# Block-0 start-up: bilinear evacuation split between VectorE and ScalarE, feature bundles 2–4 landed in the idle staging buffer, one weight load per group

A Trainium2 kernel in raw Bass, reviewed for correctness before it was run.

## The reference

~~~python
import numpy as np
import jax
import jax.numpy as jnp
def _softmax(x, axis=-1):
    return jax.nn.softmax(x, axis=axis)
def _gelu(x):
    return jax.nn.gelu(x, approximate=True)
def _silu(x):
    return jax.nn.silu(x)
def _sigmoid(x):
    return jax.nn.sigmoid(x)
def _layernorm(x, axis=-1, eps=1e-05):
    m = jnp.mean(x, axis=axis, keepdims=True)
    v = jnp.var(x, axis=axis, keepdims=True)
    return (x - m) / jnp.sqrt(v + eps)
def _scatter_add(tgt, idx, src, axis=0):
    return tgt.at[idx].add(src)
def _segment_sum(src, seg, n):
    return jax.ops.segment_sum(src, seg, n)
kernel_name = 'mk_rec_standalone_d1_rec_r8_f1486a'
def setup_inputs(seed: int=0):
    np.random.seed(seed)
    _w = jnp.asarray
    def _rec_inputs():
        import jax
        import jax.numpy as jnp
        _rk = jax.random.key(seed)
        r_feature = -0.0002422 + 0.999987 * jax.random.normal(jax.random.fold_in(_rk, 1), (2048, 200, 64), jnp.float32)
        return r_feature
    r_feature = _rec_inputs()
    def _L0_rec_setup():
        import jax, jax.numpy as jnp
        import numpy as np
        B, F, E = (256, 200, 64)
        key = jax.random.key(seed)
        k1, k2 = jax.random.split(key)
        feature = jax.random.normal(k1, (B, F, E), dtype=jnp.float32)
        weight = 0.01 * jax.random.normal(k2, (F, E, E), dtype=jnp.float32)
        return {'feature': feature, 'weight': weight}
    _L0_rec_all = _L0_rec_setup()
    _L0_rec_in = {k: v for k, v in _L0_rec_all.items() if k in ('weight',)}
    del _L0_rec_all
    return {'r_feature': r_feature, 'L0_rec_weight': _L0_rec_in['weight']}
def reference(r_feature, L0_rec_weight):
    import jax
    import jax.numpy as jnp
    def _L0_rec_ref(feature, weight):
        import jax, jax.numpy as jnp
        import numpy as np
        B, F, E = (256, 200, 64)
        bilinear = jnp.einsum('bie,ied->bid', feature, weight)
        out = jnp.einsum('bid,bjd->bij', bilinear, feature)
        return out
    y = _L0_rec_ref(r_feature, L0_rec_weight)
    return y
_drawn_inputs = setup_inputs
def setup_inputs(seed=0):
    import zlib
    import numpy as np
    out = dict(_drawn_inputs(seed))
    spreads = {}
    factors = {}
    for name, (base, spread) in spreads.items():
        noise = np.random.default_rng([zlib.crc32(name.encode()), seed]).standard_normal(out[name].shape)
        drawn = base * np.exp(spread * noise) if base else spread * noise
        out[name] = jnp.asarray(drawn.astype(out[name].dtype))
    for name, factor in factors.items():
        out[name] = (out[name] * factor).astype(out[name].dtype)
    return out
~~~

## The kernel before

This version passed the check below.

~~~python
from contextlib import ExitStack
import concourse.bass as bass
from concourse import mybir
from concourse.alu_op_type import AluOpType as ALU
F32 = mybir.dt.float32
def feature_interaction(nc, feature, weight, out):
    B, F, E = feature.shape
    NB = 128
    BLOCKS = B // NB
    FH = F // 2
    C = 4
    R = 4
    LINES = FH // C
    GROUPS = [8] * (FH // 8) + [FH % 8]
    NG = len(GROUPS)
    QUADS = NB // R
    PB = 2
    SETS_B = NB // PB
    XSLOTS = 2
    TILES = 4
    OSLOTS = 10
    WSLOTS = 4
    FA = FH // 16 * 16
    APART = 4
    TOP = FA + APART * (FH - FA - 1) + 1
    BUNDLES = [range(2 * v, 2 * v + 2) for v in range(NG // 2 - 1)] + [range(NG // 2 * 2 - 2, NG)]
    NV = len(BUNDLES)
    XPAIRS = max(sum(GROUPS[u] for u in bundle) for bundle in BUNDLES)
    assert 2 * E == 128 and B % NB == 0 and FH % 8 == C and R == 2 * PB
    assert PB * F <= 512 and OSLOTS % 2 == 0 and TOP <= NB
    feature_v = feature.rearrange("b f e -> b (f e)")
    weight_v = weight.rearrange("(m h) e d -> h e m d", h=2)
    out_v = out.rearrange("b (m h) j -> m b (h j)", h=2)
    transposed_at = {3: 0, 9: 1, 19: 2, 29: 3, 40: 4, 50: 5}
    weighed_at = {9: 0, 19: 1, 29: 2, 40: 3, 50: 4, 59: 5}
    assert sorted(transposed_at.values()) == sorted(weighed_at.values()) == list(range(NV))
    assert all(s // 2 + WSLOTS - 1 >= min(2 * BUNDLES[v][-1] + 1, LINES - 1) for s, v in transposed_at.items())
    assert all(PB * (s + 1) >= (8 * BUNDLES[v][-1] + 8 if v + 1 < NV else TOP) for s, v in weighed_at.items())
    uses = []
    for u in BUNDLES[0]:
        uses.append(("transposes", u))
    for v in range(NV):
        if v + 1 < NV:
            uses += [("transposes", u) for u in BUNDLES[v + 1]]
        uses += [("bilinear", u) for u in BUNDLES[v]]
    for n in range(BLOCKS):
        for s in range(SETS_B):
            uses.append(("scores", n * SETS_B + s))
            if n + 1 < BLOCKS and s in transposed_at:
                uses += [("transposes", (n + 1) * NG + u) for u in BUNDLES[transposed_at[s]]]
            if n + 1 < BLOCKS and s in weighed_at:
                uses += [("bilinear", (n + 1) * NG + u) for u in BUNDLES[weighed_at[s]]]
    turn = {use: k for k, use in enumerate(uses)}
    ctx = ExitStack()
    with ctx:
        def sbuf(name, shape):
            return ctx.enter_context(nc.sbuf_tensor(name, shape, F32))
        def sem(name):
            return ctx.enter_context(nc.semaphore(name))
        w = sbuf("w", [128, FH, E])
        ident = sbuf("ident", [128, 128])
        x = sbuf("x", [128, XSLOTS, 2 * E * XPAIRS])
        xt = sbuf("xt", [128, QUADS, QUADS, C, R])
        bl = sbuf("bl", [128, NB, NB])
        win = sbuf("win", [128, WSLOTS, R, F + 1])
        staging = sbuf("staging", [TOP, OSLOTS, PB, 2, F])
        ps = [ctx.enter_context(nc.psum_tensor(f"ps{q}", [128, 2, 512], F32)) for q in range(TILES)]
        w_loaded = [sem(f"w_loaded{i}") for i in range(NG)]
        x_loaded = [sem(f"x_loaded{i}") for i in range(XSLOTS)]
        ident_zero = sem("ident_zero")
        ident_ready = sem("ident_ready")
        transposed = sem("transposed")
        xt_stored = sem("xt_stored")
        bilinear_done = sem("bilinear_done")
        bl_stored = sem("bl_stored")
        own_filled = sem("own_filled")
        win_filled = sem("win_filled")
        scores_done = sem("scores_done")
        staged_act = sem("staged_act")
        staged_dve = sem("staged_dve")
        out_written = [sem(f"out_written{i}") for i in range(OSLOTS)]
        rest_written = [sem(f"rest_written{i}") for i in range(OSLOTS // 2)]
        margin_zero = sem("margin_zero")
        block = ctx.enter_context(nc.Block())
        def tile_of(what, at):
            return ps[turn[what, at] % TILES]
        def transpose_tile(n, u):
            cells = tile_of("transposes", n * NG + u)[:].rearrange("p l (k c r) -> p l k c r", c=C, r=R)
            return cells[:, 0:GROUPS[u] // C]
        def bilinear_tile(n, u):
            return tile_of("bilinear", n * NG + u)
        def line_of_xt(n, t):
            return xt[:, t, :, :, :] if n % 2 == 0 else xt[:, :, t, :, :]
        def group_of_xt(n, u):
            lines = slice(2 * u, 2 * u + GROUPS[u] // C)
            if n % 2 == 0:
                return xt[:, lines].rearrange("p l k c r -> p k l (c r)")
            return xt[:, :, lines].rearrange("p k l c r -> p k l (c r)")
        def quad_of_xt(n, k):
            return xt[:, 0:LINES, k, :, :] if n % 2 == 0 else xt[:, k, 0:LINES, :, :]
        def places_of(u):
            return slice(8 * u, 8 * u + GROUPS[u]) if 8 * u < FA else slice(FA, TOP, APART)
        def group_of_bl(n, u):
            return bl[:, places_of(u), :] if n % 2 == 0 else bl[:, :, places_of(u)]
        def row_of_bl(n, b):
            return bl[:, b, 0:TOP] if n % 2 else bl[:, 0:TOP, b]
        def staged_by_dve(s):
            return s % 3 == 2
        def wait_staged(engine, s):
            by_dve = (s + 1) // 3
            if staged_by_dve(s):
                engine.wait_ge(staged_dve, by_dve)
            else:
                engine.wait_ge(staged_act, s + 1 - by_dve)
        def wait_tile(engine, what, at):
            k = turn[what, at] - TILES
            if k < 0:
                return
            before, then = uses[k]
            if before == "transposes":
                engine.wait_ge(xt_stored, then + 1)
            elif before == "bilinear":
                engine.wait_ge(bl_stored, then + 1)
            else:
                wait_staged(engine, then)
        @block.sync
        def _(sp):
            def load_x(at):
                n, v = at // NV, at % NV
                if at >= XSLOTS:
                    before = at - XSLOTS
                    sp.wait_ge(transposed, before // NV * NG + BUNDLES[before % NV][-1] + 1)
                first, size = 16 * E * BUNDLES[v][0], 2 * E * sum(GROUPS[u] for u in BUNDLES[v])
                sp.dma_start(x[:, at % XSLOTS, 0:size],
                             feature_v[n * NB:(n + 1) * NB, first:first + size]
                             ).then_inc(x_loaded[at % XSLOTS], 16)
            def load_w(u):
                ms = slice(8 * u, 8 * u + GROUPS[u])
                for h in range(2):
                    sp.dma_start(w[64 * h:64 * h + 64, ms, :], weight_v[h, :, ms, :]).then_inc(w_loaded[u], 16)
            def store(s):
                slot = s % OSLOTS
                wait_staged(sp, s)
                sp.dma_start(out_v[0:FA, PB * s:PB * (s + 1), :], staging[0:FA, slot]
                             ).then_inc(out_written[slot], 16)
            for v in range(NV + XSLOTS):
                load_x(v)
                if v < NV:
                    for u in BUNDLES[v]:
                        load_w(u)
            for n in range(BLOCKS):
                for s in range(SETS_B):
                    store(n * SETS_B + s)
                    if s - 2 in transposed_at:
                        at = (n + 1) * NV + transposed_at[s - 2] + XSLOTS
                        if at < BLOCKS * NV:
                            load_x(at)
            for slot in range(OSLOTS):
                uses = (BLOCKS * SETS_B - slot + OSLOTS - 1) // OSLOTS
                sp.wait_ge(out_written[slot], 16 * uses)
                if slot % 2:
                    sp.wait_ge(rest_written[slot // 2], 16 * uses)
        @block.gpsimd
        def _(pool):
            nc.gpsimd.memset(ident[:], 0.0).then_inc(ident_zero, 1)
            pool.wait_ge(ident_zero, 1)
            nc.gpsimd.affine_select(out=ident[:], in_=ident[:], compare_op=ALU.not_equal, fill=1.0,
                                    base=0, pattern=[[-1, 128]], channel_multiplier=1
                                    ).then_inc(ident_ready, 1)
            def store_rest(s):
                slot = s % OSLOTS
                wait_staged(pool, s - 1)
                wait_staged(pool, s)
                nc.gpsimd.dma_start(out_v[FA:FH, PB * (s - 1):PB * (s + 1), :],
                                    staging[FA:TOP:APART, slot - 1:slot + 1].rearrange("p s b h j -> p (s b) (h j)")
                                    ).then_inc(rest_written[slot // 2], 16)
            for s in range(1, BLOCKS * SETS_B, 2):
                store_rest(s)
        @block.tensor
        def _(pe):
            def transposes(n, u):
                v = min(u // 2, NV - 1)
                at = n * NV + v
                if u == BUNDLES[v][0]:
                    pe.wait_ge(x_loaded[at % XSLOTS], 16 * (at // XSLOTS + 1))
                wait_tile(pe, "transposes", n * NG + u)
                for c in range(GROUPS[u]):
                    m = 8 * (u - BUNDLES[v][0]) + c
                    last = nc.tensor.transpose(transpose_tile(n, u)[:, c // C, :, c % C, :],
                                               x[:, at % XSLOTS, 2 * E * m:2 * E * (m + 1)], ident[:])
                last.then_inc(transposed, 1)
            def bilinear(n, u):
                pe.wait_ge(xt_stored, n * NG + u + 1)
                if n == 0:
                    pe.wait_ge(w_loaded[u], 32)
                wait_tile(pe, "bilinear", n * NG + u)
                for c in range(GROUPS[u]):
                    m = 8 * u + c
                    for h in range(2):
                        last = nc.tensor.matmul(bilinear_tile(n, u)[64 * h:64 * h + 64, c // 4, NB * (c % 4):NB * (c % 4 + 1)],
                                                w[64 * h:64 * h + 64, m, :],
                                                line_of_xt(n, m // C)[64 * h:64 * h + 64, :, m % C, :],
                                                start=True, stop=True)
                last.then_inc(bilinear_done, 1)
            def scores(n, k, i):
                s = n * SETS_B + 2 * k + i
                if k == 0 and i == 0:
                    pe.wait_ge(bl_stored, (n + 1) * NG)
                if i == 0:
                    pe.wait_ge(win_filled, n * QUADS + k + 1)
                tile = tile_of("scores", s)
                wait_tile(pe, "scores", s)
                for b in range(PB):
                    for h in range(2):
                        last = nc.tensor.matmul(tile[0:TOP, h, F * b:F * (b + 1)],
                                                row_of_bl(n, R * k + PB * i + b)[64 * h:64 * h + 64],
                                                win[64 * h:64 * h + 64, (n * QUADS + k) % WSLOTS, PB * i + b,
                                                    1 - h:1 - h + F],
                                                start=True, stop=True)
                last.then_inc(scores_done, 1)
            pe.wait_ge(ident_ready, 1)
            for u in BUNDLES[0]:
                transposes(0, u)
            for v in range(NV):
                if v + 1 < NV:
                    for u in BUNDLES[v + 1]:
                        transposes(0, u)
                for u in BUNDLES[v]:
                    bilinear(0, u)
            for n in range(BLOCKS):
                for s in range(SETS_B):
                    scores(n, s // 2, s % 2)
                    if n + 1 < BLOCKS and s in transposed_at:
                        for u in BUNDLES[transposed_at[s]]:
                            transposes(n + 1, u)
                    if n + 1 < BLOCKS and s in weighed_at:
                        for u in BUNDLES[weighed_at[s]]:
                            bilinear(n + 1, u)
        def stage(engine, copy, staged, s):
            slot = s % OSLOTS
            engine.wait_ge(scores_done, s + 1)
            used = s // OSLOTS
            if used:
                engine.wait_ge(out_written[slot], 16 * used)
                engine.wait_ge(rest_written[slot // 2], 16 * used)
            copy(staging[:, slot, :, :, :].rearrange("p b h j -> p h b j"),
                 tile_of("scores", s)[0:TOP, :, 0:PB * F].rearrange("p h (b j) -> p h b j", j=F)
                 ).then_inc(staged, 1)
        @block.scalar
        def _(act):
            def store_xt(n, u):
                act.wait_ge(transposed, n * NG + u + 1)
                lines = GROUPS[u] // C
                if n:
                    act.wait_ge(bilinear_done, n * NG)
                    act.wait_ge(own_filled, (n - 1) * QUADS + 2 * u + lines)
                nc.scalar.copy(group_of_xt(n, u), transpose_tile(n, u).rearrange("p l k c r -> p k l (c r)")
                               ).then_inc(xt_stored, 1)
            def store_bl(n, u):
                act.wait_ge(bilinear_done, n * NG + u + 1)
                if n:
                    after = 8 * u + GROUPS[u] if 8 * u < FA else TOP
                    act.wait_ge(scores_done, (n - 1) * SETS_B + (after + PB - 1) // PB)
                cells = "p (c b) -> p c b" if n % 2 == 0 else "p (c b) -> p b c"
                weighed = bilinear_tile(n, u)[:].rearrange("p a c -> p (a c)")[:, 0:NB * GROUPS[u]]
                nc.scalar.copy(group_of_bl(n, u), weighed.rearrange(cells, b=NB)).then_inc(bl_stored, 1)
            act.wait_ge(margin_zero, 3)
            for u in BUNDLES[0]:
                store_xt(0, u)
            for v in range(NV):
                if v + 1 < NV:
                    for u in BUNDLES[v + 1]:
                        store_xt(0, u)
                for u in BUNDLES[v]:
                    store_bl(0, u)
            for n in range(BLOCKS):
                for s in range(SETS_B):
                    if not staged_by_dve(n * SETS_B + s):
                        stage(act, nc.scalar.copy, staged_act, n * SETS_B + s)
                    if n + 1 < BLOCKS and s in transposed_at:
                        for u in BUNDLES[transposed_at[s]]:
                            store_xt(n + 1, u)
                    if n + 1 < BLOCKS and s in weighed_at:
                        for u in BUNDLES[weighed_at[s]]:
                            store_bl(n + 1, u)
        @block.vector
        def _(dve):
            def fill_own(q):
                n, k = q // QUADS, q % QUADS
                if k == 0:
                    dve.wait_ge(xt_stored, (n + 1) * NG)
                if q >= WSLOTS:
                    dve.wait_ge(scores_done, 2 * (q - WSLOTS) + 2)
                nc.vector.tensor_copy(win[:, q % WSLOTS, :, 1:F + 1:2].rearrange("p r (g c) -> p r g c", c=C),
                                      quad_of_xt(n, k).rearrange("p g c r -> p r g c")
                                      ).then_inc(own_filled, 1)
            def fill_other(q):
                dve.wait_ge(own_filled, q + 1)
                slot = q % WSLOTS
                nc.vector.tensor_copy(win[64:128, slot, :, 0:F:2], win[0:64, slot, :, 1:F + 1:2])
                nc.vector.tensor_copy(win[0:64, slot, :, 2:F + 1:2], win[64:128, slot, :, 1:F + 1:2]
                                      ).then_inc(win_filled, 1)
            nc.vector.memset(bl[:, FA:TOP, :], 0.0).then_inc(margin_zero, 1)
            nc.vector.memset(bl[:, 0:FA, FA:TOP], 0.0).then_inc(margin_zero, 1)
            nc.vector.memset(bl[:, TOP:NB, FA:TOP], 0.0).then_inc(margin_zero, 1)
            LAST = BLOCKS * QUADS
            for q in range(WSLOTS - 1):
                fill_own(q)
                if q:
                    fill_other(q - 1)
            for q in range(LAST):
                if q + WSLOTS - 1 < LAST:
                    fill_own(q + WSLOTS - 1)
                if q + WSLOTS - 2 < LAST:
                    fill_other(q + WSLOTS - 2)
                for s in (2 * q, 2 * q + 1):
                    if staged_by_dve(s):
                        stage(dve, nc.vector.tensor_copy, staged_dve, s)
def kernel(r_feature, L0_rec_weight):
    import numpy as np
    import concourse.bacc as bacc
    from concourse.bass_utils import run_bass_kernel_spmd
    nc = bacc.Bacc("TRN2", target_bir_lowering=False, num_devices=1, dynamic_dma_scratch_size=2048)
    feature = np.ascontiguousarray(r_feature)
    weight = np.ascontiguousarray(L0_rec_weight)
    B, F, _ = feature.shape
    feature_dram = nc.dram_tensor("feature_dram", feature.shape, F32, kind="ExternalInput").ap()
    weight_dram = nc.dram_tensor("weight_dram", weight.shape, F32, kind="ExternalInput").ap()
    out_dram = nc.dram_tensor("out_dram", (B, F, F), F32, kind="ExternalOutput").ap()
    feature_interaction(nc, feature_dram, weight_dram, out_dram)
    done = run_bass_kernel_spmd(nc, [{"feature_dram": feature, "weight_dram": weight}], core_ids=[0])
    return done.results[0]["out_dram"]
~~~

## The change

The change shortens the start of the kernel, before any scores exist. Feature bundles 2, 3 and 4 of block 0 are loaded at once into the still unused `staging` buffer, so they no longer wait for one of the two `x` slots. VectorE, idle at that point, evacuates the first ten bilinear groups of block 0 and counts them on `bl_begun`, while ScalarE keeps the transposes and the last three groups. Each weight group becomes a single 128-partition DMA, and ScalarE waits for the zeroed margin only where it needs it.

~~~diff
--- before.py
+++ after.py
@@ -24,13 +24,15 @@
     APART = 4
     TOP = FA + APART * (FH - FA - 1) + 1
     BUNDLES = [range(2 * v, 2 * v + 2) for v in range(NG // 2 - 1)] + [range(NG // 2 * 2 - 2, NG)]
     NV = len(BUNDLES)
+    ASIDE = range(XSLOTS, NV - 1)
+    BY_DVE = range(0, BUNDLES[NV - 1][0])
     XPAIRS = max(sum(GROUPS[u] for u in bundle) for bundle in BUNDLES)
     assert 2 * E == 128 and B % NB == 0 and FH % 8 == C and R == 2 * PB
     assert PB * F <= 512 and OSLOTS % 2 == 0 and TOP <= NB
     feature_v = feature.rearrange("b f e -> b (f e)")
-    weight_v = weight.rearrange("(m h) e d -> h e m d", h=2)
+    weight_v = weight.rearrange("(m h) e d -> (h e) m d", h=2)
     out_v = out.rearrange("b (m h) j -> m b (h j)", h=2)
     transposed_at = {3: 0, 9: 1, 19: 2, 29: 3, 40: 4, 50: 5}
     weighed_at = {9: 0, 19: 1, 29: 2, 40: 3, 50: 4, 59: 5}
     assert sorted(transposed_at.values()) == sorted(weighed_at.values()) == list(range(NV))
@@ -62,9 +64,9 @@
         x = sbuf("x", [128, XSLOTS, 2 * E * XPAIRS])
         xt = sbuf("xt", [128, QUADS, QUADS, C, R])
         bl = sbuf("bl", [128, NB, NB])
         win = sbuf("win", [128, WSLOTS, R, F + 1])
-        staging = sbuf("staging", [TOP, OSLOTS, PB, 2, F])
+        staging = sbuf("staging", [NB, OSLOTS, PB, 2, F])
         ps = [ctx.enter_context(nc.psum_tensor(f"ps{q}", [128, 2, 512], F32)) for q in range(TILES)]
         w_loaded = [sem(f"w_loaded{i}") for i in range(NG)]
         x_loaded = [sem(f"x_loaded{i}") for i in range(XSLOTS)]
         ident_zero = sem("ident_zero")
@@ -72,17 +74,35 @@
         transposed = sem("transposed")
         xt_stored = sem("xt_stored")
         bilinear_done = sem("bilinear_done")
         bl_stored = sem("bl_stored")
+        bl_begun = sem("bl_begun")
+        x_aside = [sem(f"x_aside{v}") for v in ASIDE]
         own_filled = sem("own_filled")
         win_filled = sem("win_filled")
         scores_done = sem("scores_done")
         staged_act = sem("staged_act")
         staged_dve = sem("staged_dve")
         out_written = [sem(f"out_written{i}") for i in range(OSLOTS)]
         rest_written = [sem(f"rest_written{i}") for i in range(OSLOTS // 2)]
         margin_zero = sem("margin_zero")
+        aside = staging[:].rearrange("p s b h j -> p (s b h j)")
+        assert (NV - 1) % XSLOTS == 1 and len(ASIDE) * 32 * E <= OSLOTS * PB * 2 * F
         block = ctx.enter_context(nc.Block())
+        def x_of(at):
+            if at in ASIDE:
+                first = 32 * E * (at - ASIDE[0])
+                return aside[:, first:first + 32 * E]
+            return x[:, at % XSLOTS, :]
+        def loads_before(at):
+            return sum(t % XSLOTS == at % XSLOTS and t not in ASIDE for t in range(at))
+        def last_before(at):
+            return max([t for t in range(at) if t % XSLOTS == at % XSLOTS and t not in ASIDE], default=-1)
+        def wait_bl(engine, n, u):
+            if n == 0 and u in BY_DVE:
+                engine.wait_ge(bl_begun, u + 1)
+            else:
+                engine.wait_ge(bl_stored, n * NG + u + 1 - len(BY_DVE))
         def tile_of(what, at):
             return ps[turn[what, at] % TILES]
         def transpose_tile(n, u):
             cells = tile_of("transposes", n * NG + u)[:].rearrange("p l (k c r) -> p l k c r", c=C, r=R)
@@ -119,26 +139,25 @@
             before, then = uses[k]
             if before == "transposes":
                 engine.wait_ge(xt_stored, then + 1)
             elif before == "bilinear":
-                engine.wait_ge(bl_stored, then + 1)
+                wait_bl(engine, then // NG, then % NG)
             else:
                 wait_staged(engine, then)
         @block.sync
         def _(sp):
             def load_x(at):
                 n, v = at // NV, at % NV
-                if at >= XSLOTS:
-                    before = at - XSLOTS
+                before = last_before(at)
+                if before >= 0 and at not in ASIDE:
                     sp.wait_ge(transposed, before // NV * NG + BUNDLES[before % NV][-1] + 1)
                 first, size = 16 * E * BUNDLES[v][0], 2 * E * sum(GROUPS[u] for u in BUNDLES[v])
-                sp.dma_start(x[:, at % XSLOTS, 0:size],
+                sp.dma_start(x_of(at)[:, 0:size],
                              feature_v[n * NB:(n + 1) * NB, first:first + size]
-                             ).then_inc(x_loaded[at % XSLOTS], 16)
+                             ).then_inc(x_aside[at - ASIDE[0]] if at in ASIDE else x_loaded[at % XSLOTS], 16)
             def load_w(u):
                 ms = slice(8 * u, 8 * u + GROUPS[u])
-                for h in range(2):
-                    sp.dma_start(w[64 * h:64 * h + 64, ms, :], weight_v[h, :, ms, :]).then_inc(w_loaded[u], 16)
+                sp.dma_start(w[:, ms, :], weight_v[:, ms, :]).then_inc(w_loaded[u], 16)
             def store(s):
                 slot = s % OSLOTS
                 wait_staged(sp, s)
                 sp.dma_start(out_v[0:FA, PB * s:PB * (s + 1), :], staging[0:FA, slot]
@@ -181,19 +200,22 @@
             def transposes(n, u):
                 v = min(u // 2, NV - 1)
                 at = n * NV + v
                 if u == BUNDLES[v][0]:
-                    pe.wait_ge(x_loaded[at % XSLOTS], 16 * (at // XSLOTS + 1))
+                    if at in ASIDE:
+                        pe.wait_ge(x_aside[at - ASIDE[0]], 16)
+                    else:
+                        pe.wait_ge(x_loaded[at % XSLOTS], 16 * (loads_before(at) + 1))
                 wait_tile(pe, "transposes", n * NG + u)
                 for c in range(GROUPS[u]):
                     m = 8 * (u - BUNDLES[v][0]) + c
                     last = nc.tensor.transpose(transpose_tile(n, u)[:, c // C, :, c % C, :],
-                                               x[:, at % XSLOTS, 2 * E * m:2 * E * (m + 1)], ident[:])
+                                               x_of(at)[:, 2 * E * m:2 * E * (m + 1)], ident[:])
                 last.then_inc(transposed, 1)
             def bilinear(n, u):
                 pe.wait_ge(xt_stored, n * NG + u + 1)
                 if n == 0:
-                    pe.wait_ge(w_loaded[u], 32)
+                    pe.wait_ge(w_loaded[u], 16)
                 wait_tile(pe, "bilinear", n * NG + u)
                 for c in range(GROUPS[u]):
                     m = 8 * u + c
                     for h in range(2):
@@ -204,9 +226,11 @@
                 last.then_inc(bilinear_done, 1)
             def scores(n, k, i):
                 s = n * SETS_B + 2 * k + i
                 if k == 0 and i == 0:
-                    pe.wait_ge(bl_stored, (n + 1) * NG)
+                    if n == 0:
+                        wait_bl(pe, 0, BY_DVE[-1])
+                    wait_bl(pe, n, NG - 1)
                 if i == 0:
                     pe.wait_ge(win_filled, n * QUADS + k + 1)
                 tile = tile_of("scores", s)
                 wait_tile(pe, "scores", s)
@@ -242,9 +266,9 @@
             used = s // OSLOTS
             if used:
                 engine.wait_ge(out_written[slot], 16 * used)
                 engine.wait_ge(rest_written[slot // 2], 16 * used)
-            copy(staging[:, slot, :, :, :].rearrange("p b h j -> p h b j"),
+            copy(staging[0:TOP, slot, :, :, :].rearrange("p b h j -> p h b j"),
                  tile_of("scores", s)[0:TOP, :, 0:PB * F].rearrange("p h (b j) -> p h b j", j=F)
                  ).then_inc(staged, 1)
         @block.scalar
         def _(act):
@@ -257,23 +281,25 @@
                 nc.scalar.copy(group_of_xt(n, u), transpose_tile(n, u).rearrange("p l k c r -> p k l (c r)")
                                ).then_inc(xt_stored, 1)
             def store_bl(n, u):
                 act.wait_ge(bilinear_done, n * NG + u + 1)
+                if n == 0 and 8 * u >= FA:
+                    act.wait_ge(margin_zero, 3)
                 if n:
                     after = 8 * u + GROUPS[u] if 8 * u < FA else TOP
                     act.wait_ge(scores_done, (n - 1) * SETS_B + (after + PB - 1) // PB)
                 cells = "p (c b) -> p c b" if n % 2 == 0 else "p (c b) -> p b c"
                 weighed = bilinear_tile(n, u)[:].rearrange("p a c -> p (a c)")[:, 0:NB * GROUPS[u]]
                 nc.scalar.copy(group_of_bl(n, u), weighed.rearrange(cells, b=NB)).then_inc(bl_stored, 1)
-            act.wait_ge(margin_zero, 3)
             for u in BUNDLES[0]:
                 store_xt(0, u)
             for v in range(NV):
                 if v + 1 < NV:
                     for u in BUNDLES[v + 1]:
                         store_xt(0, u)
                 for u in BUNDLES[v]:
-                    store_bl(0, u)
+                    if u not in BY_DVE:
+                        store_bl(0, u)
             for n in range(BLOCKS):
                 for s in range(SETS_B):
                     if not staged_by_dve(n * SETS_B + s):
                         stage(act, nc.scalar.copy, staged_act, n * SETS_B + s)
@@ -299,12 +325,17 @@
                 slot = q % WSLOTS
                 nc.vector.tensor_copy(win[64:128, slot, :, 0:F:2], win[0:64, slot, :, 1:F + 1:2])
                 nc.vector.tensor_copy(win[0:64, slot, :, 2:F + 1:2], win[64:128, slot, :, 1:F + 1:2]
                                       ).then_inc(win_filled, 1)
+            LAST = BLOCKS * QUADS
             nc.vector.memset(bl[:, FA:TOP, :], 0.0).then_inc(margin_zero, 1)
             nc.vector.memset(bl[:, 0:FA, FA:TOP], 0.0).then_inc(margin_zero, 1)
             nc.vector.memset(bl[:, TOP:NB, FA:TOP], 0.0).then_inc(margin_zero, 1)
-            LAST = BLOCKS * QUADS
+            for u in BY_DVE:
+                dve.wait_ge(bilinear_done, u + 1)
+                weighed = bilinear_tile(0, u)[:].rearrange("p a c -> p (a c)")
+                nc.vector.tensor_copy(group_of_bl(0, u), weighed.rearrange("p (c b) -> p c b", b=NB)
+                                      ).then_inc(bl_begun, 1)
             for q in range(WSLOTS - 1):
                 fill_own(q)
                 if q:
                     fill_other(q - 1)
~~~

## The check

The check is the build for the chip, then a run in the instruction-level simulator with its race detector on. The run must end, and the outputs must be finite and agree with the reference within bounds. The ways it can end:

A. it passes
B. a data race: two accesses to the same memory (SBUF, PSUM or DRAM) that nothing orders, a PSUM bank conflict among them
C. a semaphore race: a wait that different increments can meet, or an increment or clear that is not ordered with a wait and can change what the wait sees
D. deadlock or hang: instructions wait on each other for ever, whether the build finds the cycle, the simulator stops, or the run times out
E. NaN or inf turns up in an output or on the way
F. wrong values: finite, but they differ from the reference by more than the check allows
G. a read of memory that was never written or still holds another tile's data, or an access out of bounds
H. the build refuses the kernel: no space, an operand or instruction that the hardware rules do not allow, or a check of the builder such as low-precision accumulation
I. the chip stops the program with an error

## The review, before the run

Constants: NG=13, NV=6, FA=96, TOP=109, `ASIDE`={2,3,4}, `BY_DVE`={0..9}.

**`bl` in block 0 (least trust).** VectorE issues three memsets, then copies groups 0–9.
- `group_of_bl(0, u)` is `bl[:, 8u:8u+8, :]`, which covers all 128 columns.
- The second memset writes `bl[:, 0:FA, FA:TOP]`, that is rows 0–95, columns 96–108. Every one of the ten copies therefore rewrites bytes that this memset wrote.
- Previously ScalarE made these copies behind `act.wait_ge(margin_zero, 3)`. That wait has been removed from the start, and VectorE never waits on `margin_zero`.
- The only wait before the first copy is `dve.wait_ge(bilinear_done, u + 1)`. For u=0 it leads back through PE to `xt_stored`, `transposed`, the loads and `ident_ready`. None of these passes through the memsets now.
- Only queue order separates the two writes. The Trainium skill's page "VectorE: DVE Perf Modes" says the pipeline drain is no visibility fence and shows same-engine read-after-write going stale. It does not settle write-after-write.
- The kernel itself waits on its own `own_filled` before `fill_other`, and its three memsets are cut so that they never overlap each other. That suggests unsynchronised VectorE overlaps were being avoided.
- The condition `8 * u >= FA` suggests the overlap for u<12 was overlooked. In-order writes would give right values, so the exposure is to the race detector.

**ScalarE groups 10–12.** Groups 10 and 11 also overlap the second memset without a margin wait. PE waits for `bl_begun` (B2 reuses B0's tile) before B10, so `bilinear_done >= 11` follows the memsets. Group 12 waits explicitly. Safe.

**PSUM tiles.** Uses 4 and 5 are B0 and B1; 8 and 9 are B2 and B3. T12 (20) waits for B6 via `bl_begun >= 7`, B8 (21) for B7, B12 (25) for B8, and scores 0 (26) for B9. Scores 1 (27) waits for B10 via `bl_stored >= 1`. No tile is rewritten while being read.

**`bl_stored` counts.** Block 0 adds 3. Later thresholds are `n*13+u+1-10`, so block 1 group 0 waits for 4. The first score waits for `bl_begun >= 10` and `bl_stored >= 3`. Correct.

**`staging` as landing area.** It needs 3·2048=6144 of 8000 floats on 128 partitions. Each bundle has its own semaphore and a wait for 16. `stage` waits `scores_done >= s+1`, which follows all block-0 transposes in PE order, so no live data is overwritten. `staging[0:TOP, ...]` keeps the copy shapes. Per-partition space is unchanged.

**`x` slots.** Load 5 follows load 1 (`transposed >= 4`), load 6 follows load 0 (`>= 2`), load 7 follows load 5 (`>= 13`). `loads_before` gives 1, 1, 2, so the waits are 32, 32, 48. No two loads are in flight on one semaphore.

**Weights.** h has stride 4096 and e has 64 steps of 64, so `(h e)` merges exactly. Partition 64h+e receives `weight[2m+h, e]`. One DMA adds 16 and the wait is 16.

**Deadlock.** VectorE's ten copies need only earlier PE work. T12 needs `bl_begun >= 7`, hence B6, already issued. `fill_own(0)` needs 13 transposes, none of which needs `win`. SP's load 7 needs T12, and the weights of the bilinear groups ahead of T12 on PE are queued earlier. No cycle.

**Values, NaN, bounds.** The fp32 copies keep the old mapping. Groups 0–9 have eight pairs, so the full 1024 columns are written before being read. The margins PE reads are covered by `bl_begun` and by group 12's margin wait.

All else closes on a line of code. What remains is VectorE's memset followed by its own overlapping copies with no semaphore between them.

A 0.41, B 0.52, C 0.01, D 0.01, E 0.01, F 0.01, G 0.01, H 0.01, I 0.01

Forecast: B

## The result

The version failed with a data race.

~~~text
RaceCondition: Single-core race (core 0)
WRITE(bl) without proper synchronization with prior op WRITE(bl) which is DVE instruction #2, but this WRITE is only synchronized with DVE instructions through #0.
Prior Instruction I-19160 : DVE Memset out=[dt.float32@bl_set+96:[[16384, 128], [128, 96], [1, 13]]] mode=Const constant=0  update:S[margin_zero]++1
Current Instruction I-19163 : DVE TensorCopy wait:S[bilinear_done]>=1 out=[dt.float32@bl_set:[[16384, 128], [1, 1024]]] in=[dt.float32@ps0_set:[[1024, 128], [1, 1024]]]  update:S[bl_begun]++1
~~~

## The repair

A later version passed the same check. Against the failing version:

~~~diff
--- before.py
+++ after.py
@@ -330,6 +330,7 @@
             nc.vector.memset(bl[:, FA:TOP, :], 0.0).then_inc(margin_zero, 1)
             nc.vector.memset(bl[:, 0:FA, FA:TOP], 0.0).then_inc(margin_zero, 1)
             nc.vector.memset(bl[:, TOP:NB, FA:TOP], 0.0).then_inc(margin_zero, 1)
+            dve.wait_ge(margin_zero, 3)
             for u in BY_DVE:
                 dve.wait_ge(bilinear_done, u + 1)
                 weighed = bilinear_tile(0, u)[:].rearrange("p a c -> p (a c)")
~~~

## Why

**The fault.** Two VectorE instructions write the same bytes of `bl`, and nothing orders them except their place in the VectorE queue.

The first is the second margin memset:

`nc.vector.memset(bl[:, 0:FA, FA:TOP], 0.0).then_inc(margin_zero, 1)`

With `FA` = 96 and `TOP` = 109 it writes rows 0–95, columns 96–108. The message prints this as `bl_set+96:[[16384, 128], [128, 96], [1, 13]]`.

The second is the first of the new VectorE copies, `nc.vector.tensor_copy(group_of_bl(0, u), ...)` with u = 0. `group_of_bl(0, 0)` is `bl[:, 0:8, :]`, printed as `[[16384, 128], [1, 1024]]`. The wait `S[bilinear_done]>=1` in the message fixes u as 0. The two writes share rows 0–7, columns 96–108, which is 8 × 13 = 104 floats on every partition.

**Why no semaphore connects them.** The copy's only wait is `dve.wait_ge(bilinear_done, u + 1)`. Traced backwards, bilinear group 0 on PE waits for `xt_stored` and `w_loaded[0]`. `xt_stored` comes from ScalarE, which waited for `transposed`, which in turn needed `x_loaded` and `ident_ready`. No VectorE increment lies on that path, so the tool reports synchronisation with DVE only "through #0".

In the passing version ScalarE made these copies behind `act.wait_ge(margin_zero, 3)`. The change moved groups 0–9 to VectorE and also deleted that wait. It kept a margin wait only for ScalarE groups with `8 * u >= FA`. Yet groups 0–9, and also 10 and 11, overlap the second memset in columns 96–108.

By the code, the deletion matters as much as the move. The old wait stood before the first `store_xt`. It would have carried `margin_zero` through `xt_stored` and `bilinear_done` to VectorE. Keeping it is another possible repair (not run), which makes the first transposes' evacuation wait for the memsets again.

**How far the exposure reaches.** Groups 0 and 1 have no path through VectorE. Bilinear group 2 is use 8 and takes over the tile of use 4, group 0, so PE waits for `bl_begun >= 1` before it. From u = 2 on, the copies therefore follow copy 0's completion. The tool stopped at its first report, so whether it would also object to a later copy is not shown.

**The repair.** It is one line, `dve.wait_ge(margin_zero, 3)`, between the memsets and the copy loop. The three memsets add exactly three, nothing else increments the semaphore, and it is never cleared. At 3, all margin writes are complete before copy 0 starts.

This is a cure. It puts a real completion wait between the overlapping writes. It also strengthens ScalarE groups 10 and 11, whose order after the memset runs through `bl_begun`: that increment now follows a wait on the memsets themselves. The wait cannot deadlock, because the memsets stand before it in code and wait for nothing.

The repaired version passed with every other line of the change unchanged. The `staging` landing area, the merged weight DMA, the `x` slot counts and the split `bl_stored` thresholds therefore have nothing to do with the failure.

The evidence does not settle whether a wait for 2 would satisfy the checker (not run), nor whether the values would have come out wrong.

## On a chip

This is not settled: the Trainium skill's page "VectorE: DVE Perf Modes" reports stale same-engine reads after writes when no semaphore stands between them, but it measures no write after write. If the memset's zeros did land last, the bilinear rows of feature pairs 0–7 for batches 96–108 would be zeroed in part, and their scores would be wrong without an error. In the code the copy starts only after loads, transposes and matmuls, so the memsets have probably finished by then, but no run shows this and no line guarantees it.

## The review in hindsight

The forecast was right, and so was the place. The deciding step was tracing `dve.wait_ge(bilinear_done, u + 1)` back for u = 0 and finding that "None of these passes through the memsets now". That is the tool's "only synchronized with DVE instructions through #0". Working out rows 0–95, columns 96–108 against `bl[:, 8u:8u+8, :]` gave the overlap.

One sentence was looser. The closing "its own overlapping copies with no semaphore between them" covers all ten copies, but from u = 2 on there is a path through copy 0, because bilinear group 2 waits for `bl_begun >= 1`.

Groups 10 and 11 were then closed as "Safe" because the wait on `bl_begun` follows the memsets. In the failing version that rests on a later VectorE increment covering earlier VectorE instructions. The passing kernel relies on the same thing: in `fill_other` the second copy alone raises `win_filled`, and PE then reads what both copies wrote. Nothing in the run speaks against this step, but the review did not state its ground.

## What to carry to other kernels

When work moves from one engine to another, list every wait that stood in front of it on the old engine and find each one again on the path to the new place. A wait deleted early in a queue may have ordered other engines' accesses through later semaphores. Two overlapping writes on one VectorE queue need a completion wait or an explicit drain between them: the race detector here did not accept queue order. Compare the full extents of a memset and of a later copy, columns as well as rows, before narrowing a wait to some groups.
